# A change to a kernel

A Trainium2 kernel in raw Bass. Each change is traced through the code before it is run; then its result is given, and at the end why.

## The inputs

From the reference program:

~~~python
kernel_name = 'mk_cond_resid_d4_seqx_r2_3bbf1d'
~~~

The reference program's inputs, by name, type and shape:

~~~text
x: float32 [128, 128, 2048]
cond_128: float32 [128, 128]
fside_S_0: float32 [128]
L0_cond_weight: float32 [128, 32, 9]
L0_cond_c_weight: float32 [128, 128]
L1_cond_W0: float32 [128, 128]
L1_cond_b0: float32 [128]
L1_cond_W1: float32 [128, 128]
L1_cond_b1: float32 [128]
L1_cond_W2: float32 [128, 8]
L1_cond_b2: float32 [8]
L1_cond_weight: float32 [8, 128, 128, 1]
L1_cond_bias_k: float32 [8, 128]
L2_cond_weight: float32 [128, 32, 9]
L2_cond_c_weight: float32 [128, 128]
L3_cond_W0: float32 [128, 128]
L3_cond_b0: float32 [128]
L3_cond_W1: float32 [128, 128]
L3_cond_b1: float32 [128]
L3_cond_W2: float32 [128, 8]
L3_cond_b2: float32 [8]
L3_cond_weight: float32 [8, 128, 128, 1]
L3_cond_bias_k: float32 [8, 128]
~~~

## The kernel

This version passes the check below. Parts that the changes do not touch are left out, as marked.

~~~python
from contextlib import ExitStack
import concourse.bass as bass
from concourse import mybir
F32 = mybir.dt.float32
ALU = mybir.AluOpType
ACT = mybir.ActivationFunctionType
AX = mybir.AxisListType
P = 128
GROUPS = 4
CG = P // GROUPS
PH = 4
PAR = 2
BLOCK = PH * PAR
BANK = 512
PB = 2
PRODUCTS = 4
SPREAD = 4
WARMING = 8
EYE_ROW = 1
ONLY_EVEN, BOTH, SIGNED, ONLY_ODD = range(PRODUCTS)
PROD_ORDER = (BOTH, SIGNED, ONLY_EVEN, ONLY_ODD)
A, B_HALF = 0, 1
LOWER, UPPER = slice(0, P // 2), slice(P // 2, P)
LEADING, TRAILING = (0, 1), (2, 3)
CONV_SIGNALS = 8
COPIES = 3
def conditioned_layers(nc, x, wide, bias_k, b2, experts, expert_rows, conv_w, out):
    B, C, L = x.shape
    PAIRS = B // PB
    EXPERTS = bias_k.shape[0]
    R = L // BLOCK
    ROW = R + 1
    XROW = L + BLOCK
    T = PB * ROW
    HALF = PH * T + 1
    SLICE = P * P // PH
    SETS = SLICE // BANK
    LEAD = 2
    assert C == P and B == P and PB * R == BANK and PAR * R == BANK and PAIRS > 4
    mix_dram = [nc.dram_tensor(f"mix_dram{m}", (B, P * P), F32).ap() for m in range(2)]
    with ExitStack() as ctx:
        def sb(name, shape, dtype=F32):
            return ctx.enter_context(nc.sbuf_tensor(name, shape, dtype))
        def sem(name):
            return ctx.enter_context(nc.semaphore(name))
        xin = sb("xin", [P, PB * XROW])
        x2 = sb("x2", [P, PAR * HALF])
# ... lines 48 to 51 left out
        outb = sb("outb", [P, PB, L])
# ... lines 53 to 55 left out
        bias_now = sb("bias_now", [P, (LEAD + 1) * PB, 2])
# ... lines 57 to 64 left out
        psum = ctx.enter_context(nc.psum_tensor("psum", [P, 2, 4, BANK], F32))
# ... lines 66 to 76 left out
        AHEAD = 14
        home_of = [j % len(homes) for j in range(AHEAD)] + [4, 5]
        LAST_IN_SHARED, LAST_IN_Y = ((8, 9), (10, 11)), ((6, 7), (14, 15))
        ATT_BANK = ((A, 0), (B_HALF, 3))
        wide_at = [0]
        def field(cols):
            wide_at[0] += cols
            return wide_sb[:, wide_at[0] - cols:wide_at[0]]
# ... lines 85 to 113 left out
        agg_pe = sem("agg_pe")
        agg_taken = {"act": sem("agg_taken_act"), "dve": sem("agg_taken_dve")}
        agg_stored = [sem(f"agg_stored{j}") for j in range(2 * SETS)]
        picked = sem("picked")
        x_loaded = sem("x_loaded")
        diff_ready = [sem(f"diff_ready{v}") for v in range(2)]
        conv_done = [sem(f"conv_done{v}") for v in range(2)]
        shared_ready = [sem(f"shared_ready{v}") for v in range(2)]
        sums_taken = [sem(f"sums_taken{v}") for v in range(2)]
        y_ready = [sem(f"y_ready{v}") for v in range(2)]
        mix_loaded = [sem(f"mix_loaded{m}") for m in range(2)]
        mix_done = [sem(f"mix_done{m}") for m in range(2)]
        x2_ready = sem("x2_ready")
        out_ready = sem("out_ready")
        out_stored = [sem(f"out_stored{b}") for b in range(PB)]
        SMALL_LOADS = 16 * 2
        MIX_LOADS = 16 * PH
        def half_of(j):
            return A if j < 2 else 1 - j % 2 if j < AHEAD else j % 2
        BY_DVE = (2, 4)
        def taken(j):
            who = "dve" if j in BY_DVE else "act"
            return agg_taken[who], sum((k in BY_DVE) == (j in BY_DVE) for k in range(j + 1))
        def same_home_before(j):
            return max(k for k in range(j) if home_of[k] == home_of[j])
        def load_x_on(queue, n):
            for b in range(PB):
                queue.dma_start(xin[:, b * XROW + PH:b * XROW + PH + L], x[PB * n + b]).then_inc(x_loaded, 16)
        def load_mix_on(queue, m, n, home=None):
            home = m if home is None else home
            src = mix_dram[m].rearrange("b (g i o) -> i b g o", g=GROUPS, i=CG)
            for r in range(PH):
                queue.dma_start(mixw[home][CG * r:CG * (r + 1)], src[:, bass.ds(PB * n, PB)]
                                ).then_inc(mix_loaded[home], 16)
        def whole(i):
            return isinstance(i, int)
        def pipeline(eng, step):
            step(0)
            step(1)
            with nc.Fori(2, PAIRS - 2, engines=[eng.engine], hint_back_edge=True) as i:
                step(i)
            for i in range(PAIRS - 2, PAIRS + 2):
                step(i)
        def has_front(i):
            return not (whole(i) and i >= PAIRS)
        def has_middle(i):
            return not (whole(i) and not 1 <= i <= PAIRS)
        def has_back(i):
            return not (whole(i) and i < 2)
        def has_next(i):
            return not (whole(i) and i + 1 >= PAIRS)
        def diff_of(v, kind):
            if v == 0:
                return diff0[:, PROD_ORDER.index(kind)]
            return {BOTH: diff2[:, 0], SIGNED: diff2[:, 1], ONLY_EVEN: diff0[:, 0], ONLY_ODD: diff0[:, 1]}[kind]
        block = ctx.enter_context(nc.Block())
        @block.sync
        def _(sp):
            def load_taps(v):
                for d, into in enumerate((prod_w[v][:, ONLY_EVEN], centre_taps[v], prod_w[v][:, ONLY_ODD])):
                    sp.dma_start(into, conv_w[v][:, d]).then_inc(taps_loaded[v], 16)
            def load_rows(m):
                sp.wait_ge(rows_clear[m], 1)
                for at, given in ((slice(0, P, SPREAD), slice(0, P // SPREAD)),
                                  (slice(EYE_ROW, P, CG), slice(P // SPREAD, P // SPREAD + PH))):
                    into = rows[m][at, :].rearrange("q (n c) -> q n c", n=SETS)
                    sp.dma_start(into, expert_rows[m][:, given].rearrange("n q c -> q n c")
                                 ).then_inc(rows_loaded[m], 16)
            def columns_of(m, j):
                return mix_dram[m].rearrange("b (r c) -> b r c", r=PH)[:, :, j * BANK:(j + 1) * BANK]
            sp.wait_ge(par_loaded, 16)
            load_rows(0)
            load_taps(0)
            load_x_on(sp, 0)
            load_rows(1)
            load_taps(1)
            def store_agg(j):
                m, part = divmod(j, SETS)
                sp.wait_ge(*taken(j))
                sp.dma_start(columns_of(m, part), homes[home_of[j]]).then_inc(agg_stored[j], 16)
            for j in range(AHEAD):
                store_agg(j)
            def step(i):
                if whole(i) and i == 0:
                    for j in range(AHEAD, 2 * SETS):
                        store_agg(j)
                if whole(i) and i == 1:
                    for j in range(SETS, 2 * SETS):
                        sp.wait_ge(agg_stored[j], 16)
                    sp.wait_ge(taps_ready, 2)
                    load_mix_on(sp, 1, 0)
                if whole(i) and i == PAIRS:
                    sp.wait_ge(mix_done[0], PB * PAIRS)
                    load_mix_on(sp, 1, PAIRS - 1, home=0)
                if has_back(i):
                    for b in range(PB):
                        if whole(i) and i == PAIRS + 1 and b == PB - 1:
                            for part in range(2):
                                sp.wait_ge(out_ready, PB * PAIRS + part)
                                at = slice(part * L // 2, (part + 1) * L // 2)
                                sp.dma_start(out[B - 1, :, at], outb[:, b, at]).then_inc(out_stored[b], 16)
                            continue
                        sp.wait_ge(out_ready, PB * (i - 2) + b + 1)
                        sp.dma_start(out[PB * (i - 2) + b], outb[:, b, :]).then_inc(out_stored[b], 16)
                    if has_front(i):
                        sp.wait_ge(mix_done[1], PB * (i - 1))
                        load_mix_on(sp, 1, i - 1)
                if not (whole(i) and i + 2 >= PAIRS):
                    sp.wait_ge(diff_ready[0], PRODUCTS * (i + 2))
                    load_x_on(sp, i + 2)
                if has_next(i):
                    sp.wait_ge(mix_done[0], PB * (i + 1))
                    load_mix_on(sp, 0, i + 1)
            pipeline(sp, step)
            for b in range(PB):
                sp.wait_ge(out_stored[b], 16 * (PAIRS + b))
        @block.gpsimd
        def _(pool):
            pool.memset(rows[1], 0.0).then_inc(rows_clear[1], 1)
            for b in range(PB):
                pool.memset(xin[:, b * XROW:b * XROW + PH], 0.0)
                e = pool.memset(xin[:, b * XROW + PH + L:(b + 1) * XROW], 0.0)
            e.then_inc(edges_clear, 1)
            pool.memset(x2[:], 0.0).then_inc(x2_clear, 1)
            pool.wait_ge(par_loaded, 16)
            step = [0]
            def done(ins):
                step[0] += 1
                ins.then_inc(taps_step, 1)
                pool.wait_ge(taps_step, step[0])
            for v in range(2):
                middle = centre_taps[v]
                w = prod_w[v]
                pool.wait_ge(taps_loaded[v], 16 * 3)
                for s in range(PH):
                    centre = middle[:, s, CG * s:CG * (s + 1)]
                    pool.tensor_tensor(centre, centre, small_eye, ALU.add)
                done(pool.tensor_tensor(w[:, SIGNED], w[:, ONLY_EVEN], w[:, ONLY_ODD], ALU.add))
                pool.tensor_scalar(middle, middle, 0.5, None, ALU.mult)
                done(pool.tensor_scalar(w[:, SIGNED], w[:, SIGNED], 0.5, None, ALU.mult))
                done(pool.tensor_tensor(w[:, BOTH], w[:, SIGNED], middle, ALU.add))
                pool.tensor_tensor(w[:, SIGNED], middle, w[:, SIGNED], ALU.subtract).then_inc(taps_ready, 1)
        @block.tensor
        def _(pe):
# ... lines 258 to 262 left out
            for m in range(2):
                pe.matmul(psum[:, A, m, 0:B], par[m]["w0"], emb_sb, start=True, stop=True).then_inc(mlp_pe, 1)
            for v in range(2):
                pe.matmul(psum[:, A, 2 + v, 0:B], ctx_sb[v], emb_sb, start=True, stop=True).then_inc(ctx_pe, 1)
            for m in range(2):
                pe.wait_ge(mlp_act, 1 + m)
                pe.matmul(psum[:, A, m, 0:B], par[m]["w1"], hid[m]["h"][:], start=True, stop=True).then_inc(mlp_pe, 1)
            pe.wait_ge(small_loaded, SMALL_LOADS)
            for m in range(2):
# ... lines 272 to 284 left out
            def bias_through_experts(m):
                pe.wait_ge(experts_loaded[m], 16)
                for n in range(2):
                    mm = pe.matmul(psum[:, B_HALF, 2 * m + n, :], hid[m]["beta"][:],
                                   expert_sb[m][:, PH * n:PH * (n + 1), :], start=True, stop=True)
                mm.then_inc(through_pe, 1)
            def finish_bias(m):
                pe.wait_ge(blended, m + 1)
                into = psum[:, B_HALF, 2 * m, 0:B]
                pe.matmul(into, hid[m]["h"][:], eye_sb, start=True, stop=False)
                pe.matmul(into, eye_sb, hid[m]["beta"][:], start=False, stop=False)
                pe.matmul(into, bias_k_sb[:, m, :], hid[m]["att_t"][0:CG, :], start=False, stop=True
                          ).then_inc(bias_pe, 1)
            def aggregate(m, j, half):
                for r in range(PH):
                    mm = pe.matmul(psum[:, half, r, :], hid[m]["att_t"][CG * r:CG * (r + 1), :],
                                   rows[m][CG * r:CG * (r + 1), j * BANK:(j + 1) * BANK],
                                   start=True, stop=True)
                mm.then_inc(agg_pe, 1)
# ... lines 304 to 311 left out
            finish_bias(0)
            finish_bias(1)
            pe.wait_ge(bias_ready, 2)
            aggregate(0, 2, half_of(2))
            for j in range(3, AHEAD):
                if j == SETS:
                    pe.wait_ge(rows_loaded[1], 16 * 2)
                pe.wait_ge(*taken(j - 2))
                aggregate(j // SETS, j % SETS, half_of(j))
            def conv_tile(v, kind, half, s, g, cols, start=False, stop=False):
                at = slice(CG * g, CG * (g + 1))
                moving = diff_of(v, kind).rearrange("p (s b m) -> p s b m", s=PH, b=PB)[at, s, :, 0:R]
                return pe.matmul(psum[cols, half, g, :], prod_w[v][at, kind, s, cols], moving,
                                 start=start, stop=stop, skip_group_check=True)
            def wide_set(v, kind, half, s, groups, start=False, stop=False):
                for g in groups:
                    for cols in (LOWER, UPPER):
                        mm = conv_tile(v, kind, half, s, g, cols, start, stop)
                return mm
            def divided_set(v, s, groups, halves):
                for g in groups:
                    mm = conv_tile(v, ONLY_EVEN, halves[0], s, g, LOWER, stop=s == 1)
                    other = conv_tile(v, ONLY_ODD, halves[1], s + 2, g, UPPER)
                return mm
            def conv(v, n, a_free, b_free, diffs, late, halves=(A, B_HALF)):
                A, B_HALF = halves
                sem_a, count_a = a_free
                pe.wait_ge(taps_ready, v + 1)
                pe.wait_ge(diff_ready[v], diffs[0])
                pe.wait_ge(sem_a, count_a)
                wide_set(v, BOTH, A, 0, LEADING, start=True)
                late()
                wide_set(v, BOTH, A, 1, LEADING)
                wide_set(v, BOTH, A, 0, TRAILING, start=True)
                wide_set(v, BOTH, A, 2, LEADING)
                wide_set(v, BOTH, A, 1, TRAILING)
                wide_set(v, BOTH, A, 3, LEADING).then_inc(conv_done[v], 1)
                wide_set(v, BOTH, A, 2, TRAILING)
                sem_b, count_b = b_free
                pe.wait_ge(diff_ready[v], diffs[1])
                pe.wait_ge(sem_b, count_b)
                wide_set(v, SIGNED, B_HALF, 0, LEADING, start=True)
                wide_set(v, BOTH, A, 3, TRAILING).then_inc(conv_done[v], 1)
                for s in range(1, PH):
                    mm = wide_set(v, SIGNED, B_HALF, s, LEADING)
                    if s == PH - 1:
                        mm.then_inc(conv_done[v], 1)
                    wide_set(v, SIGNED, B_HALF, s - 1, TRAILING, start=s == 1)
                pe.wait_ge(diff_ready[v], diffs[2])
                pe.wait_ge(shared_ready[v], COPIES * n + 1)
                wide_set(v, ONLY_EVEN, A, 3, LEADING)
                wide_set(v, SIGNED, B_HALF, 3, TRAILING).then_inc(conv_done[v], 1)
                wide_set(v, ONLY_EVEN, A, 2, LEADING)
                wide_set(v, ONLY_EVEN, A, 3, TRAILING)
                pe.wait_ge(shared_ready[v], COPIES * n + 2)
                divided_set(v, 0, LEADING, halves)
                wide_set(v, ONLY_EVEN, A, 2, TRAILING)
                divided_set(v, 1, LEADING, halves).then_inc(conv_done[v], 1)
                pe.wait_ge(shared_ready[v], COPIES * n + 3)
                divided_set(v, 0, TRAILING, halves)
                wide_set(v, ONLY_ODD, B_HALF, 0, LEADING)
                divided_set(v, 1, TRAILING, halves).then_inc(conv_done[v], 1)
                wide_set(v, ONLY_ODD, B_HALF, 1, LEADING, stop=True).then_inc(conv_done[v], 1)
                wide_set(v, ONLY_ODD, B_HALF, 0, TRAILING)
            def conv_tail(v, half=B_HALF):
                wide_set(v, ONLY_ODD, half, 1, TRAILING, stop=True).then_inc(conv_done[v], 1)
            def mix_set(m, half, b, g, rows_at, home=None):
                home = m if home is None else home
                for r in rows_at:
                    at = slice(CG * r, CG * (r + 1))
                    for cols in (LOWER, UPPER):
                        mm = pe.matmul(psum[cols, half, r, :], mixw[home][at, b, g, cols], y[home][at, :, g, b, :],
                                       start=g == 0, stop=g == GROUPS - 1)
                return mm
            def mix(m, n, a_free, a_free_trailing, b_free, late):
                pe.wait_ge(y_ready[m], 2 * n + 2)
                pe.wait_ge(mix_loaded[m], MIX_LOADS * (n + 1))
                pe.wait_ge(*a_free)
                mix_set(m, A, 0, 0, LEADING)
                late()
                mix_set(m, A, 0, 1, LEADING)
                pe.wait_ge(*a_free_trailing)
                mix_set(m, A, 0, 0, TRAILING)
                for g in range(2, GROUPS):
                    mix_set(m, A, 0, g, LEADING)
                    mix_set(m, A, 0, g - 1, TRAILING)
                pe.wait_ge(*b_free)
                mix_set(m, B_HALF, 1, 0, LEADING)
                mix_set(m, A, 0, GROUPS - 1, TRAILING).then_inc(mix_done[m], 1)
                for g in range(1, GROUPS):
                    mix_set(m, B_HALF, 1, g, LEADING)
                    mix_set(m, B_HALF, 1, g - 1, TRAILING)
            def half_mix(b, home, late):
                mix_set(1, b, b, 0, LEADING, home)
                late()
                for g in range(1, GROUPS):
                    mix_set(1, b, b, g, LEADING, home)
                    mix_set(1, b, b, g - 1, TRAILING, home)
            def half_mix_tail(b, home):
                mix_set(1, b, b, GROUPS - 1, TRAILING, home).then_inc(mix_done[1], 1)
            def mix_tail(m):
                mix_set(m, B_HALF, 1, GROUPS - 1, TRAILING).then_inc(mix_done[m], 1)
            def nothing():
                pass
            def front(i):
                if whole(i) and i == 0:
                    conv(0, 0, taken(AHEAD - 1), taken(AHEAD - 2), (1, 2, 4), nothing)
                else:
                    conv(0, i, (x2_ready, PB * (i - 1) + 1), (x2_ready, PB * (i - 1) + 2),
                         (PRODUCTS * i + (1 if whole(i) and i == 1 else 3),
                          PRODUCTS * i + (2 if whole(i) and i == 1 else 4), PRODUCTS * i + 4), lambda: mix_tail(0))
            def last(i):
                n = i - 2
                if has_front(i):
                    mix(1, n, (sums_taken[0], COPIES * i + 1), (sums_taken[0], COPIES * i + 2),
                        (sums_taken[0], COPIES * i + 3), lambda: conv_tail(0))
            def last_two():
                n = PAIRS - 1
                pe.wait_ge(y_ready[1], 2 * n)
                pe.wait_ge(mix_loaded[1], MIX_LOADS * n)
                pe.wait_ge(x2_ready, PB * PAIRS - 1)
                half_mix(0, 1, lambda: mix_tail(0))
                conv(1, n, (x2_ready, PB * PAIRS), (out_ready, PB * (n - 1) + 1),
                     (PRODUCTS * n + 1, PRODUCTS * n + 2, PRODUCTS * n + 4), lambda: half_mix_tail(0, 1),
                     halves=(B_HALF, A))
                pe.wait_ge(sums_taken[1], COPIES * n + 2)
                half_mix(1, 1, lambda: conv_tail(1, A))
                pe.wait_ge(y_ready[1], 2 * PAIRS)
                pe.wait_ge(mix_loaded[0], MIX_LOADS * (PAIRS + 1))
                half_mix(0, 0, lambda: half_mix_tail(1, 1))
                pe.wait_ge(out_ready, PB * n)
                half_mix(1, 0, lambda: half_mix_tail(0, 0))
                half_mix_tail(1, 0)
            def middle(i):
                n = i - 1
                diffs = (PRODUCTS * n + 1, PRODUCTS * n + 2, PRODUCTS * n + 4)
                if has_back(i):
                    conv(1, n, (out_ready, PB * (i - 2) + 1), (out_ready, PB * (i - 2) + 2), diffs,
                         lambda: mix_tail(1))
                else:
                    conv(1, n, (sums_taken[0], COPIES * i + 2), (sums_taken[0], COPIES * i + 3), diffs,
                         lambda: conv_tail(0))
            def first_mix(i):
                if whole(i) and i == 0:
                    mix(0, 0, taken(AHEAD), taken(AHEAD), taken(AHEAD + 1), nothing)
                else:
                    mix(0, i, (sums_taken[1], COPIES * (i - 1) + 1), (sums_taken[1], COPIES * (i - 1) + 2),
                        (sums_taken[1], COPIES * (i - 1) + 3), lambda: conv_tail(1))
            def step(i):
                if has_front(i):
                    front(i)
                if whole(i) and i == 0:
                    conv_tail(0)
                    for j in range(AHEAD, 2 * SETS):
                        pe.wait_ge(sums_taken[0], 2 + j - AHEAD)
                        aggregate(j // SETS, j % SETS, half_of(j))
                if whole(i) and i >= PAIRS:
                    if i == PAIRS:
                        last_two()
                    return
                if has_back(i):
                    last(i)
                if has_middle(i):
                    middle(i)
                if has_front(i):
                    first_mix(i)
            pipeline(pe, step)
        @block.scalar
        def _(act):
# ... lines 481 to 488 left out
            for layer, (bias, hout) in enumerate((("b0", "h"), ("b1", "h1"))):
                for m in range(2):
                    act.wait_ge(mlp_pe, 2 * layer + m + 1)
                    nc.scalar.activation(hid[m][hout][:], psum[:, A, m, 0:B], ACT.Gelu,
                                         bias=par[m][bias]).then_inc(mlp_act, 1)
            for m in range(2):
                act.wait_ge(max_ready, 1 + m)
                nc.scalar.activation(hid[m]["exp"][:], psum[:, A, 2 + m, 0:EXPERTS], ACT.Exp, bias=hid[m]["nmax"][:],
                                     accum_out=hid[m]["sum"][:]).then_inc(mlp_act, 1)
            def take_agg(j):
                act.wait_ge(agg_pe, j + 1)
                if j >= len(homes):
                    act.wait_ge(agg_stored[same_home_before(j)], 16)
                nc.scalar.copy(homes[home_of[j]], psum[:, half_of(j), :, :]).then_inc(agg_taken["act"], 1)
            for j in range(AHEAD):
                if j not in BY_DVE:
                    take_agg(j)
                if j == AHEAD - 1:
                    act.wait_ge(diff_ready[0], PRODUCTS)
                    load_x_on(act, 1)
            act.wait_ge(taps_ready, 1)
# ... lines 510 to 512 left out
            def all_stored(sets):
                for j in sets:
                    act.wait_ge(agg_stored[j], 16)
            def take_sums(v, n, halves=(A, B_HALF), home=None):
                A, B_HALF = halves
                home = v if home is None else home
                done = CONV_SIGNALS * n
                if not (whole(n) and n == 0):
                    act.wait_ge(y_ready[v], 2 * n)
                else:
                    all_stored(LAST_IN_SHARED[v])
                act.wait_ge(conv_done[v], done + 2)
                nc.scalar.copy(shared[v][:, 0], psum[:, A, :, :]).then_inc(shared_ready[v], 1)
                into = y[home][:].rearrange("p j g b m -> p j g (b m)")
                act.wait_ge(conv_done[v], done + 3)
                nc.scalar.copy(shared[v][:, 1, 0:2], psum[:, B_HALF, 0:2, :]).then_inc(shared_ready[v], 1)
                act.wait_ge(conv_done[v], done + 4)
                nc.scalar.copy(shared[v][:, 1, 2:4], psum[:, B_HALF, 2:4, :]).then_inc(shared_ready[v], 1)
                if whole(n) and n == 0:
                    all_stored(LAST_IN_Y[v])
                act.wait_ge(conv_done[v], done + 5)
                nc.scalar.copy(into[:, 0, 0:2], psum[:, A, 0:2, :]).then_inc(sums_taken[v], 1)
                act.wait_ge(conv_done[v], done + 6)
                nc.scalar.copy(into[:, 0, 2:4], psum[:, A, 2:4, :]).then_inc(sums_taken[v], 1)
                act.wait_ge(conv_done[v], done + 8)
                nc.scalar.copy(into[:, 1], psum[:, B_HALF, :, :]).then_inc(sums_taken[v], 1)
            def give_out(i, b, parts=1):
                n = i - 2
                act.wait_ge(mix_done[1], PB * n + b + 1)
                if not (whole(i) and i == 2):
                    act.wait_ge(out_stored[b], 16 * n)
                for part in range(parts):
                    at = slice(part * R // parts, (part + 1) * R // parts)
                    nc.scalar.activation(
                        outb[:, b, :].rearrange("p (m j r) -> p m j r", j=PAR, r=PH)[:, at],
                        psum[:, b, :, :].rearrange("p r (j m) -> p m j r", j=PAR)[:, at], ACT.Identity,
                        bias=bias_now[:, b, 1:2]).then_inc(out_ready, 1)
            def step(i):
                if not (whole(i) and i == 0):
                    if has_middle(i):
                        act.wait_ge(x2_ready, PB * i)
                    else:
                        act.wait_ge(out_ready, PB * (i - 2))
                act.wait_ge(bias_ready, 2)
                nc.scalar.copy(bias_now[:], bias_table[:, bass.ds(PB * i, (LEAD + 1) * PB), :]).then_inc(picked, 1)
                act.wait_ge(picked, i + 1)
                if has_front(i):
                    take_sums(0, i)
                if whole(i) and i == 0:
                    for j in range(AHEAD, 2 * SETS):
                        take_agg(j)
                if whole(i) and i >= PAIRS:
                    give_out(i, 0)
                    if i == PAIRS:
                        take_sums(1, PAIRS - 1, halves=(B_HALF, A), home=0)
                        give_out(i, 1)
                    else:
                        give_out(i, 1, parts=2)
                    return
                if has_back(i):
                    for b in range(PB):
                        give_out(i, b)
                if has_middle(i):
                    take_sums(1, i - 1)
                if has_front(i):
                    if whole(i) and i == 0:
                        act.wait_ge(x2_clear, 1)
                    for b in range(PB):
                        act.wait_ge(mix_done[0], PB * i + b + 1)
                        into = x2[:].rearrange("p (j c) -> p j c", j=PAR)[:, :, 0:PH * T]
                        into = into.rearrange("p j (r b m) -> p j r b m", r=PH, b=PB)[:, :, :, b, 0:R]
                        nc.scalar.activation(into, psum[:, b, :, :].rearrange("p r (j m) -> p j r m", j=PAR),
                                             ACT.Identity, bias=bias_now[:, 2 * PB + b, 0:1]).then_inc(x2_ready, 1)
            pipeline(act, step)
        @block.vector
        def _(dve):
            chain = [0]
            def link(ins):
                chain[0] += 1
                ins.then_inc(dve_step, 1)
                dve.wait_ge(dve_step, chain[0])
            def diff_of_xin(n, kinds):
                dve.wait_ge(x_loaded, 16 * PB * (n + 1))
                eighths = xin[:].rearrange("p (m c) -> p c m", c=BLOCK)
                at = [eighths[:, PH * (q % 2):PH * (q % 2 + 1), q // 2:q // 2 + T - 1] for q in range(4)]
                make_diffs(0, at, kinds, lambda kind: diff_of(0, kind).rearrange(
                    "p (s c) -> p s c", s=PH)[:, :, 0:T - 1])
            def diff_of_x2(n, kinds):
                dve.wait_ge(x2_ready, PB * (n + 1))
                size = PH * T - 1
                at = [x2[:, start:start + size] for start in (HALF - 1, 0, HALF, 1)]
                make_diffs(1, at, kinds, lambda kind: diff_of(1, kind)[:, 0:size])
            def make_diffs(v, at, kinds, into):
                for kind in kinds:
                    in0, in1, op = {ONLY_EVEN: (at[0], at[2], ALU.subtract), BOTH: (at[1], at[2], ALU.add),
                                    SIGNED: (at[2], at[1], ALU.subtract), ONLY_ODD: (at[3], at[1], ALU.subtract)}[kind]
                    nc.vector.tensor_tensor(into(kind), in0, in1, op).then_inc(diff_ready[v], 1)
            nc.vector.memset(hid[0]["att_t"][:], 0.0).then_inc(blank, 1)
            nc.vector.memset(ones[:], 1.0)
            nc.vector.memset(bias_k_sb[:], 0.0).then_inc(filled, 1)
            nc.vector.memset(rows[0], 0.0).then_inc(rows_clear[0], 1)
            for m in range(2):
                link(nc.vector.memset(hid[m]["att"][:], 0.0))
                link(nc.vector.memset(hid[m]["att"][:, 0, EYE_ROW:EYE_ROW + 1], 1.0))
            nc.vector.memset(bias_table[:, 0:LEAD * PB, :], 0.0)
            link(nc.vector.memset(bias_table[:, LEAD * PB + B:, :], 0.0))
            dve.wait_ge(par_loaded, 16)
            for v in range(2):
                dve.wait_ge(ctx_pe, v + 1)
                nc.vector.tensor_scalar(hid[v]["beta"][:], psum[:, A, 2 + v, 0:B], fside_sb, None, ALU.add
                                        ).then_inc(beta_ready, 1)
            for m in range(2):
                dve.wait_ge(mlp_pe, 5 + m)
                nc.vector.tensor_reduce(hid[m]["nmax"][:], psum[:, A, 2 + m, 0:EXPERTS], AX.X, ALU.max,
                                        negate=True).then_inc(max_ready, 1)
            for m in range(2):
                h = hid[m]
                dve.wait_ge(mlp_act, 5 + m)
                link(nc.vector.reciprocal(h["inv"][:], h["sum"][:]))
                nc.vector.tensor_scalar(h["att"][:, :, 0], h["exp"][:], h["inv"][:], None, ALU.mult).then_inc(att_ready, 1)
            for m in range(2):
                dve.wait_ge(mlp_pe, 7 + m)
                half, bank = ATT_BANK[m]
                nc.vector.tensor_copy(hid[m]["att_t"][:], psum[:, half, bank, 0:B]).then_inc(att_t_ready, 1)
            for m in range(2):
                dve.wait_ge(through_pe, m + 1)
                link(nc.vector.tensor_tensor(
                    weighted[m], psum[:, B_HALF, 2 * m:2 * m + 2, :].rearrange("p n (k o) -> p (n k) o", o=P),
# ... lines 641 to 643 left out
            for m in range(2):
                dve.wait_ge(bias_pe, m + 1)
                nc.vector.tensor_copy(bias_table[:, LEAD * PB:LEAD * PB + B, m], psum[:, B_HALF, 2 * m, 0:B]
                                      ).then_inc(bias_ready, 1)
            for j in BY_DVE:
                dve.wait_ge(agg_pe, j + 1)
                nc.vector.tensor_copy(homes[home_of[j]], psum[:, half_of(j), :, :]).then_inc(agg_taken["dve"], 1)
            dve.wait_ge(edges_clear, 1)
            diff_of_xin(0, (BOTH, SIGNED, ONLY_EVEN, ONLY_ODD))
            def outputs(v, n, home=None):
                home = v if home is None else home
                flat = y[home][:].rearrange("p j g b m -> p j (g b m)")
                kept = shared[v][:].rearrange("p j g c -> p j (g c)")
                dve.wait_ge(shared_ready[v], COPIES * n + 3)
                dve.wait_ge(sums_taken[v], COPIES * n + 2)
                nc.vector.tensor_tensor(flat[:, 0], flat[:, 0], kept[:, 1], ALU.subtract).then_inc(y_ready[v], 1)
                dve.wait_ge(sums_taken[v], COPIES * n + 3)
                nc.vector.tensor_tensor(flat[:, 1], flat[:, 1], kept[:, 0], ALU.add).then_inc(y_ready[v], 1)
            def step(i):
                if has_middle(i):
                    diff_of_x2(i - 1, (BOTH, SIGNED))
                    if has_front(i):
                        dve.wait_ge(conv_done[0], CONV_SIGNALS * i + 2)
                    diff_of_x2(i - 1, (ONLY_EVEN,))
                    if has_front(i):
                        dve.wait_ge(conv_done[0], CONV_SIGNALS * i + 4)
                    diff_of_x2(i - 1, (ONLY_ODD,))
                if has_front(i):
                    outputs(0, i)
                if whole(i) and i == 0:
                    dve.wait_ge(conv_done[0], CONV_SIGNALS)
                    diff_of_xin(1, (BOTH, SIGNED, ONLY_EVEN, ONLY_ODD))
                elif has_next(i):
                    dve.wait_ge(conv_done[0], CONV_SIGNALS * i + 8)
                    diff_of_xin(i + 1, (ONLY_EVEN, ONLY_ODD))
                    if has_middle(i):
                        dve.wait_ge(conv_done[1], CONV_SIGNALS * (i - 1) + 6)
                    diff_of_xin(i + 1, (BOTH,))
                    if has_middle(i):
                        dve.wait_ge(conv_done[1], CONV_SIGNALS * i)
                    diff_of_xin(i + 1, (SIGNED,))
                if has_middle(i):
                    outputs(1, i - 1, 0 if whole(i) and i == PAIRS else 1)
            pipeline(dve, step)
def kernel(x, cond_128, fside_S_0, L0_cond_weight, L0_cond_c_weight, L1_cond_W0, L1_cond_b0, L1_cond_W1, L1_cond_b1,
           L1_cond_W2, L1_cond_b2, L1_cond_weight, L1_cond_bias_k, L2_cond_weight, L2_cond_c_weight, L3_cond_W0,
           L3_cond_b0, L3_cond_W1, L3_cond_b1, L3_cond_W2, L3_cond_b2, L3_cond_weight, L3_cond_bias_k):
    import numpy as np
    import concourse.bacc as bacc
    from concourse.bass_utils import run_bass_kernel_spmd
    nc = bacc.Bacc("TRN2", target_bir_lowering=False, num_devices=1)
    arrays = {}
    def give(name, a):
        a = np.ascontiguousarray(a)
        arrays[name] = a
        return nc.dram_tensor(name, a.shape, mybir.dt.from_np(a.dtype), kind="ExternalInput").ap()
    def blocks(w):
        w = np.asarray(w)
        o, c, k = w.shape
        pad = k // 2
        w = w.reshape(o // c, c, c, k).transpose(0, 2, 3, 1)
        t = np.zeros((o // c, c, 3, 4, 4, c), np.float32)
        for d in range(3):
            for s in range(4):
                for r in range(4):
                    tap = 4 * (d - 1) + s - r + pad
                    if 0 <= tap < k:
                        t[:, :, d, s, r] = w[:, :, tap]
        return t.reshape(o, 3, 4, 4 * c)
    def expert_rows(w, eye):
        w = np.asarray(w)[..., 0].transpose(0, 2, 1)
        w = w.reshape(w.shape[0], 4, 8, -1).transpose(2, 1, 0, 3).reshape(8, 4 * w.shape[0], -1)
        return np.concatenate([w, eye.reshape(4, 8, -1).transpose(1, 0, 2)], axis=1)
    def expert_matrices(w):
        return np.asarray(w)[..., 0].transpose(2, 0, 1)
    def col(a):
        return np.asarray(a).reshape(-1, 1)
    x = np.asarray(x)
    p = x.shape[1]
    eye = np.eye(p, dtype=np.float32)
    small = np.eye(p // 4, dtype=np.float32)
    wide = [np.asarray(cond_128).T, eye, np.concatenate([small] * 4), col(fside_S_0),
            np.asarray(L0_cond_c_weight).T, np.asarray(L2_cond_c_weight).T,
            L1_cond_W0, L1_cond_W1, L1_cond_W2, col(L1_cond_b0), col(L1_cond_b1),
            L3_cond_W0, L3_cond_W1, L3_cond_W2, col(L3_cond_b0), col(L3_cond_b1)]
    args = {
        "x": give("x", x),
        "wide": give("wide", np.concatenate([np.asarray(a) for a in wide], axis=1)),
        "bias_k": give("bias_k", np.stack([np.asarray(L1_cond_bias_k), np.asarray(L3_cond_bias_k)], axis=1)),
        "b2": give("b2", np.stack([np.asarray(L1_cond_b2), np.asarray(L3_cond_b2)])[None]),
        "experts": [give("experts_1", expert_matrices(L1_cond_weight)),
                    give("experts_3", expert_matrices(L3_cond_weight))],
        "expert_rows": [give("expert_rows_1", expert_rows(L1_cond_weight, eye)),
                        give("expert_rows_3", expert_rows(L3_cond_weight, eye))],
        "conv_w": [give("conv_w0", blocks(L0_cond_weight)), give("conv_w2", blocks(L2_cond_weight))],
        "out": nc.dram_tensor("out", x.shape, F32, kind="ExternalOutput").ap(),
    }
    conditioned_layers(nc, **args)
    r = run_bass_kernel_spmd(nc, [arrays], core_ids=[0])
    return r.results[0]["out"]
~~~

## The check

Each version is built for the chip and then run in the instruction-level simulator with its race detector on. The run must end, and the outputs must be finite and agree with the reference within bounds. A version can fail by a data race, a semaphore race, a deadlock, NaN or inf, wrong values, a read of memory that it has not written, or a refusal by the build. The simulator fills memory that was never written with NaN and refuses most reads of bytes that still belong to an earlier tile.

## Change 1, to the kernel above

~~~diff
--- before.py
+++ after.py
@@ -124,6 +124,8 @@
         mix_loaded = [sem(f"mix_loaded{m}") for m in range(2)]
         mix_done = [sem(f"mix_done{m}") for m in range(2)]
         x2_ready = sem("x2_ready")
+        x2_upper = sem("x2_upper")
+        out_upper = sem("out_upper")
         out_ready = sem("out_ready")
         out_stored = [sem(f"out_stored{b}") for b in range(PB)]
         SMALL_LOADS = 16 * 2
@@ -166,6 +168,13 @@
             if v == 0:
                 return diff0[:, PROD_ORDER.index(kind)]
             return {BOTH: diff2[:, 0], SIGNED: diff2[:, 1], ONLY_EVEN: diff0[:, 0], ONLY_ODD: diff0[:, 1]}[kind]
+        def x2_of(b, phases):
+            into = x2[:].rearrange("p (j c) -> p j c", j=PAR)[:, :, 0:PH * T]
+            into = into.rearrange("p j (r b m) -> p j r b m", r=PH, b=PB)[:, :, phases, b, 0:R]
+            return into, psum[:, b, :, :].rearrange("p r (j m) -> p j r m", j=PAR)[:, :, phases]
+        def out_of(b, phases):
+            return (outb[:, b, :].rearrange("p (m j r) -> p m j r", j=PAR, r=PH)[:, :, :, phases],
+                    psum[:, b, :, :].rearrange("p r (j m) -> p m j r", j=PAR)[:, :, :, phases])
         block = ctx.enter_context(nc.Block())
         @block.sync
         def _(sp):
@@ -208,10 +217,9 @@
                 if has_back(i):
                     for b in range(PB):
                         if whole(i) and i == PAIRS + 1 and b == PB - 1:
-                            for part in range(2):
-                                sp.wait_ge(out_ready, PB * PAIRS + part)
-                                at = slice(part * L // 2, (part + 1) * L // 2)
-                                sp.dma_start(out[B - 1, :, at], outb[:, b, at]).then_inc(out_stored[b], 16)
+                            sp.wait_ge(out_ready, PB * PAIRS)
+                            sp.wait_ge(out_upper, 1)
+                            sp.dma_start(out[B - 1, :, L // 2:L], outb[:, b, L // 2:L]).then_inc(out_stored[b], 16)
                             continue
                         sp.wait_ge(out_ready, PB * (i - 2) + b + 1)
                         sp.dma_start(out[PB * (i - 2) + b], outb[:, b, :]).then_inc(out_stored[b], 16)
@@ -318,6 +326,8 @@
                     pe.wait_ge(rows_loaded[1], 16 * 2)
                 pe.wait_ge(*taken(j - 2))
                 aggregate(j // SETS, j % SETS, half_of(j))
+            def nothing():
+                pass
             def conv_tile(v, kind, half, s, g, cols, start=False, stop=False):
                 at = slice(CG * g, CG * (g + 1))
                 moving = diff_of(v, kind).rearrange("p (s b m) -> p s b m", s=PH, b=PB)[at, s, :, 0:R]
@@ -333,7 +343,7 @@
                     mm = conv_tile(v, ONLY_EVEN, halves[0], s, g, LOWER, stop=s == 1)
                     other = conv_tile(v, ONLY_ODD, halves[1], s + 2, g, UPPER)
                 return mm
-            def conv(v, n, a_free, b_free, diffs, late, halves=(A, B_HALF)):
+            def conv(v, n, a_free, b_free, diffs, late, halves=(A, B_HALF), second=nothing):
                 A, B_HALF = halves
                 sem_a, count_a = a_free
                 pe.wait_ge(taps_ready, v + 1)
@@ -343,6 +353,7 @@
                 late()
                 wide_set(v, BOTH, A, 1, LEADING)
                 wide_set(v, BOTH, A, 0, TRAILING, start=True)
+                second()
                 wide_set(v, BOTH, A, 2, LEADING)
                 wide_set(v, BOTH, A, 1, TRAILING)
                 wide_set(v, BOTH, A, 3, LEADING).then_inc(conv_done[v], 1)
@@ -401,18 +412,19 @@
                 for g in range(1, GROUPS):
                     mix_set(m, B_HALF, 1, g, LEADING)
                     mix_set(m, B_HALF, 1, g - 1, TRAILING)
-            def half_mix(b, home, late):
+            def half_mix(b, home, late, second=nothing):
                 mix_set(1, b, b, 0, LEADING, home)
                 late()
-                for g in range(1, GROUPS):
+                mix_set(1, b, b, 1, LEADING, home)
+                second()
+                mix_set(1, b, b, 0, TRAILING, home)
+                for g in range(2, GROUPS):
                     mix_set(1, b, b, g, LEADING, home)
                     mix_set(1, b, b, g - 1, TRAILING, home)
             def half_mix_tail(b, home):
                 mix_set(1, b, b, GROUPS - 1, TRAILING, home).then_inc(mix_done[1], 1)
             def mix_tail(m):
                 mix_set(m, B_HALF, 1, GROUPS - 1, TRAILING).then_inc(mix_done[m], 1)
-            def nothing():
-                pass
             def front(i):
                 if whole(i) and i == 0:
                     conv(0, 0, taken(AHEAD - 1), taken(AHEAD - 2), (1, 2, 4), nothing)
@@ -431,14 +443,15 @@
                 pe.wait_ge(mix_loaded[1], MIX_LOADS * n)
                 pe.wait_ge(x2_ready, PB * PAIRS - 1)
                 half_mix(0, 1, lambda: mix_tail(0))
+                pe.wait_ge(x2_upper, 1)
                 conv(1, n, (x2_ready, PB * PAIRS), (out_ready, PB * (n - 1) + 1),
-                     (PRODUCTS * n + 1, PRODUCTS * n + 2, PRODUCTS * n + 4), lambda: half_mix_tail(0, 1),
-                     halves=(B_HALF, A))
-                pe.wait_ge(sums_taken[1], COPIES * n + 2)
-                half_mix(1, 1, lambda: conv_tail(1, A))
-                pe.wait_ge(y_ready[1], 2 * PAIRS)
+                     (PRODUCTS * n + 1, PRODUCTS * n + 3, PRODUCTS * n + 5), lambda: half_mix_tail(0, 1),
+                     halves=(B_HALF, A), second=lambda: pe.wait_ge(diff_ready[1], PRODUCTS * n + 2))
+                pe.wait_ge(sums_taken[1], COPIES * n + 1)
+                half_mix(1, 1, lambda: conv_tail(1, A), lambda: pe.wait_ge(sums_taken[1], COPIES * n + 2))
+                pe.wait_ge(y_ready[1], 2 * n + 3)
                 pe.wait_ge(mix_loaded[0], MIX_LOADS * (PAIRS + 1))
-                half_mix(0, 0, lambda: half_mix_tail(1, 1))
+                half_mix(0, 0, lambda: half_mix_tail(1, 1), lambda: pe.wait_ge(y_ready[1], 2 * n + 4))
                 pe.wait_ge(out_ready, PB * n)
                 half_mix(1, 0, lambda: half_mix_tail(0, 0))
                 half_mix_tail(1, 0)
@@ -534,23 +547,26 @@
                 nc.scalar.copy(into[:, 0, 0:2], psum[:, A, 0:2, :]).then_inc(sums_taken[v], 1)
                 act.wait_ge(conv_done[v], done + 6)
                 nc.scalar.copy(into[:, 0, 2:4], psum[:, A, 2:4, :]).then_inc(sums_taken[v], 1)
+                if whole(n) and v == 1 and n == PAIRS - 1:
+                    act.wait_ge(conv_done[v], done + 7)
+                    nc.scalar.copy(into[:, 1, 0:2], psum[:, B_HALF, 0:2, :]).then_inc(sums_taken[v], 1)
+                    act.wait_ge(conv_done[v], done + 8)
+                    nc.scalar.copy(into[:, 1, 2:4], psum[:, B_HALF, 2:4, :]).then_inc(sums_taken[v], 1)
+                    return
                 act.wait_ge(conv_done[v], done + 8)
                 nc.scalar.copy(into[:, 1], psum[:, B_HALF, :, :]).then_inc(sums_taken[v], 1)
-            def give_out(i, b, parts=1):
+            def give_out(i, b, phases=slice(0, PH)):
                 n = i - 2
                 act.wait_ge(mix_done[1], PB * n + b + 1)
                 if not (whole(i) and i == 2):
                     act.wait_ge(out_stored[b], 16 * n)
-                for part in range(parts):
-                    at = slice(part * R // parts, (part + 1) * R // parts)
-                    nc.scalar.activation(
-                        outb[:, b, :].rearrange("p (m j r) -> p m j r", j=PAR, r=PH)[:, at],
-                        psum[:, b, :, :].rearrange("p r (j m) -> p m j r", j=PAR)[:, at], ACT.Identity,
-                        bias=bias_now[:, b, 1:2]).then_inc(out_ready, 1)
+                nc.scalar.activation(*out_of(b, phases), ACT.Identity, bias=bias_now[:, b, 1:2]).then_inc(out_ready, 1)
             def step(i):
                 if not (whole(i) and i == 0):
                     if has_middle(i):
                         act.wait_ge(x2_ready, PB * i)
+                        if whole(i) and i == PAIRS:
+                            act.wait_ge(x2_upper, 1)
                     else:
                         act.wait_ge(out_ready, PB * (i - 2))
                 act.wait_ge(bias_ready, 2)
@@ -567,7 +583,10 @@
                         take_sums(1, PAIRS - 1, halves=(B_HALF, A), home=0)
                         give_out(i, 1)
                     else:
-                        give_out(i, 1, parts=2)
+                        give_out(i, 1, phases=slice(0, PH // 2))
+                        act.wait_ge(out_ready, PB * PAIRS)
+                        act.wait_ge(out_upper, 1)
+                        act.dma_start(out[B - 1, :, 0:L // 2], outb[:, 1, 0:L // 2]).then_inc(out_stored[1], 16)
                     return
                 if has_back(i):
                     for b in range(PB):
@@ -579,10 +598,9 @@
                         act.wait_ge(x2_clear, 1)
                     for b in range(PB):
                         act.wait_ge(mix_done[0], PB * i + b + 1)
-                        into = x2[:].rearrange("p (j c) -> p j c", j=PAR)[:, :, 0:PH * T]
-                        into = into.rearrange("p j (r b m) -> p j r b m", r=PH, b=PB)[:, :, :, b, 0:R]
-                        nc.scalar.activation(into, psum[:, b, :, :].rearrange("p r (j m) -> p j r m", j=PAR),
-                                             ACT.Identity, bias=bias_now[:, 2 * PB + b, 0:1]).then_inc(x2_ready, 1)
+                        phases = slice(0, PH // 2 if whole(i) and i == PAIRS - 1 and b == 1 else PH)
+                        nc.scalar.activation(*x2_of(b, phases), ACT.Identity, bias=bias_now[:, 2 * PB + b, 0:1]
+                                             ).then_inc(x2_ready, 1)
             pipeline(act, step)
         @block.vector
         def _(dve):
@@ -655,12 +673,49 @@
                 flat = y[home][:].rearrange("p j g b m -> p j (g b m)")
                 kept = shared[v][:].rearrange("p j g c -> p j (g c)")
                 dve.wait_ge(shared_ready[v], COPIES * n + 3)
+                if whole(n) and v == 1 and n == PAIRS - 1:
+                    mid = GROUPS // 2 * BANK
+                    dve.wait_ge(sums_taken[v], COPIES * n + 1)
+                    nc.vector.tensor_tensor(flat[:, 0, 0:mid], flat[:, 0, 0:mid], kept[:, 1, 0:mid], ALU.subtract
+                                            ).then_inc(y_ready[v], 1)
+                    dve.wait_ge(sums_taken[v], COPIES * n + 2)
+                    nc.vector.tensor_tensor(flat[:, 0, mid:], flat[:, 0, mid:], kept[:, 1, mid:], ALU.subtract
+                                            ).then_inc(y_ready[v], 1)
+                    dve.wait_ge(sums_taken[v], COPIES * n + 3)
+                    nc.vector.tensor_tensor(flat[:, 1, 0:mid], flat[:, 1, 0:mid], kept[:, 0, 0:mid], ALU.add
+                                            ).then_inc(y_ready[v], 1)
+                    dve.wait_ge(sums_taken[v], COPIES * n + 4)
+                    nc.vector.tensor_tensor(flat[:, 1, mid:], flat[:, 1, mid:], kept[:, 0, mid:], ALU.add
+                                            ).then_inc(y_ready[v], 1)
+                    return
                 dve.wait_ge(sums_taken[v], COPIES * n + 2)
                 nc.vector.tensor_tensor(flat[:, 0], flat[:, 0], kept[:, 1], ALU.subtract).then_inc(y_ready[v], 1)
                 dve.wait_ge(sums_taken[v], COPIES * n + 3)
                 nc.vector.tensor_tensor(flat[:, 1], flat[:, 1], kept[:, 0], ALU.add).then_inc(y_ready[v], 1)
+            def last_diffs():
+                n = PAIRS - 1
+                dve.wait_ge(mix_done[0], PB * PAIRS)
+                dve.wait_ge(picked, PAIRS)
+                nc.vector.tensor_scalar(*x2_of(1, slice(PH // 2, PH)), bias_now[:, 2 * PB + 1, 0:1], None, ALU.add
+                                        ).then_inc(x2_upper, 1)
+                dve.wait_ge(x2_ready, PB * PAIRS)
+                size, mid = PH * T - 1, PH // 2 * T
+                for at in (slice(0, mid), slice(mid, size)):
+                    if at.start:
+                        dve.wait_ge(x2_upper, 1)
+                    nc.vector.tensor_tensor(diff_of(1, BOTH)[:, at], x2[:, at], x2[:, HALF + at.start:HALF + at.stop],
+                                            ALU.add).then_inc(diff_ready[1], 1)
+                diff_of_x2(n, (SIGNED, ONLY_EVEN, ONLY_ODD))
+            def last_out():
+                dve.wait_ge(mix_done[1], PB * PAIRS)
+                dve.wait_ge(picked, PAIRS + 2)
+                dve.wait_ge(out_stored[1], 16 * (PAIRS - 1))
+                nc.vector.tensor_scalar(*out_of(1, slice(PH // 2, PH)), bias_now[:, 1, 1:2], None, ALU.add
+                                        ).then_inc(out_upper, 1)
             def step(i):
-                if has_middle(i):
+                if whole(i) and i == PAIRS:
+                    last_diffs()
+                elif has_middle(i):
                     diff_of_x2(i - 1, (BOTH, SIGNED))
                     if has_front(i):
                         dve.wait_ge(conv_done[0], CONV_SIGNALS * i + 2)
@@ -684,6 +739,8 @@
                     diff_of_xin(i + 1, (SIGNED,))
                 if has_middle(i):
                     outputs(1, i - 1, 0 if whole(i) and i == PAIRS else 1)
+                if whole(i) and i == PAIRS + 1:
+                    last_out()
             pipeline(dve, step)
 def kernel(x, cond_128, fside_S_0, L0_cond_weight, L0_cond_c_weight, L1_cond_W0, L1_cond_b0, L1_cond_W1, L1_cond_b1,
            L1_cond_W2, L1_cond_b2, L1_cond_weight, L1_cond_bias_k, L2_cond_weight, L2_cond_c_weight, L3_cond_W0,
~~~

### Trace

1. The hunks, in order.
- New semaphores `x2_upper` and `out_upper`.
- New helpers `x2_of` and `out_of`: views of `x2`/`outb` and `psum[:, b]`, sliced by phase r (r is the bank within a half).
- SP: the last store becomes one DMA of columns L//2:L, gated by `out_ready` and `out_upper`.
- PE: `nothing` moves up; `conv` and `half_mix` gain a `second` hook; `last_two` has new waits and counts.
- ACT `take_sums`: the last copy of v=1, n=PAIRS-1 is split in two. `give_out` takes phases. Step PAIRS waits on `x2_upper`, and step PAIRS+1 issues a DMA. The last `x2` write covers phases 0:2.
- DVE: `outputs` is split in four for the last pair; `last_diffs` and `last_out` are added.

2. Constants. B=128, PB=2, so PAIRS=64. R=256, ROW=257, T=514, HALF=2057, SETS=8. The changed branches require whole i or n, so the `Fori` body (i from 2 to 61) keeps its old paths. In trips 0, 1 and 30, ACT writes all four phases, `outputs` does two ops, and `second` is `nothing`. `half_mix` keeps its order: g0 L, late, g1 L, g0 T, g2 L, g1 T, g3 L, g2 T. The name `nothing` is defined before the default arguments use it.

3. Do DVE and ACT collide in PSUM when the last `x2` is made? ACT at i=63, b=1 reads `psum[:, 1]` phases 0:2, banks 0 and 1 of that half. DVE reads phases 2:4, banks 2 and 3. The Trainium skill's PSUM page makes the collision unit bank × quadrant, so these are apart. DVE first waits `mix_done[0]` >= 128, raised by `mix_tail(0)` inside PE's `half_mix(0, 1, ...)`. The rest of that call writes half 0 only. PE's next write into half 1 is in `conv`, after `pe.wait_ge(x2_upper, 1)` and `x2_ready` >= 128. Half 0 was free at `x2_ready` >= 127, when ACT's b=0 read finished. No conflict arises.

4. Can `x2_upper` close a cycle? DVE must finish step 63, including `outputs(1, 62)`. That needs `sums_taken[1]` = 189, which needs `conv_done[1]` = 504, from `conv_tail(1)` in `first_mix(63)`. All of it precedes `last_two`. `picked` >= 64 comes from ACT's step 63 copy. ACT step 64 waits on `x2_upper`, whose inputs are all earlier. PE has issued `mix_tail(0)` before its own wait. There is no cycle.

5. Is `bias_now` stable for DVE? At step 63, `bias_now[:, 5, 0:1]` is the value ACT uses for b=1. ACT overwrites it at step 64 only after `act.wait_ge(x2_upper, 1)`. `last_out` waits `picked` >= 66, the step 65 copy, and uses `bias_now[:, 1, 1:2]`, the same scalar as ACT. No later copy exists, so both reads hold.

6. Is overwriting upper `x2` safe against old readers? DVE's differences for n=62 raise `diff_ready[1]` to 252; PE waits for that in `conv(1, 62)` and later raises `mix_done[0]` to 128, which DVE waits for. The chain orders the write after the reads by semaphores, not by queue order. The same chain covers rewriting `diff2` and `diff0`: their `conv(0, 63)` and `conv(1, 62)` readers precede the last `mix_done[0]` increment on PE, where the skill has matmuls complete in program order.

7. Ranges of the split BOTH. mid=1028, size=2055. The first op reads `x2[:, 0:1028]` and `x2[:, 2057:3085]`, phases 0 and 1 of each parity. The second reads 1028:2055 and 3085:4112, after the `x2_upper` wait that covers DVE's own write. `x2_ready` >= 128 covers ACT's writes. The SIGNED, EVEN and ODD ops follow both waits. The skill warns that program order on DVE does not make a read after write safe; the explicit wait closes this.

8. Counts in `conv(1, 63)`. `diff_ready[1]` starts at 252: BOTH low 253, BOTH high 254, SIGNED 255, EVEN 256, ODD 257. The waits are 253, `second` 254, 255 and 257. Before `second`, only s=0 and s=1 are read, columns 0:1028. s=2 comes after it. The counts match.

9. `take_sums` with halves (B_HALF, A): its local A is half 1, its local B half 0. `sums_taken[1]` becomes 190 (half 1 banks 0,1), 191 (half 1 banks 2,3), 192 (half 0 banks 0,1), 193 (half 0 banks 2,3). Does `conv_done` = 511 mean half 0 banks 0,1 are final? The seventh signal is on `ONLY_ODD, B_HALF, 1, LEADING, stop=True`. Later PE writes to half 0 are TRAILING until the next mix, so ACT's read of banks 0,1 meets PE only in banks 2,3. The copy at 192 is sound, and the one at 193 follows signal 512 from `conv_tail(1, A)`.

10. PE reuse. `half_mix(1, 1, ...)` writes half 1 banks 0,1 after 190 and banks 2,3 after `second` at 191. Inside it, `conv_tail(1, A)` raises 512 before `second`, whose 191 needs only signal 510, so it does not block. `half_mix(0, 0, ...)` waits `y_ready[1]` >= 129, then 130.

11. `outputs(1, 63, 0)`: `y_ready[1]` starts at 126. The subtractions give 127 and 128, the additions 129 and 130, each after the `sums_taken` copy of exactly its range (mid=1024, two groups of 512). At 129, y[0] holds all of j=0 and groups 0,1 of j=1; PE reads g=0 and g=1 before `second`. 129 implies 192, so half 0 banks 0,1 are free; 130 implies 193 for banks 2,3. ACT's writes into y[0] follow `mix_tail(0)`, its last earlier reader, since conv signals after it are awaited.

12. Last output. Both engines wait `mix_done[1]` >= 128, PE's final matmul group. ACT reads half 1 banks 0,1, DVE banks 2,3. In `outb[:, 1]` with (m j r), ACT writes r 0,1 and DVE r 2,3: interleaved, with no shared byte. Would a race check by bounding range object? The printed code does not say how it compares strides; by bytes they are disjoint. Reuse of `outb` is covered on both by `out_stored[1]` >= 1008.

13. Store counts. `out_stored[1]` is 63*16=1008, then one DMA from SP and one from ACT, total 1040, the final wait 16*65. No wait sits between 1008 and 1040. Both 1008 waits precede both DMAs, because each DMA waits on `out_ready` >= 128 and `out_upper`. Two queues add to it, but only the full sum is awaited. The two column halves are disjoint and together fill the row; each reads both phase groups after both waits.

14. Operand legality. `tensor_scalar` has one fp32 PSUM input, an SBUF [P,1] scalar and an SBUF fp32 output. The views are [P,2,2,256] and [P,256,2,2], three free dims, with equal shapes on both sides. DVE may read PSUM at this dtype. ACT issuing a DMA is allowed as HWDGE.

15. Weighing. No failing count, missing wait or cycle was found. The riskiest new access is PE's write into half 1 in the last `conv`, while DVE may still read banks 2,3; `pe.wait_ge(x2_upper, 1)` closes it. What remains is how interleaved `outb` writes and a two-queue semaphore are judged. The forecast is that the version passes.

Verdict before the run: it passes the check (chance of passing: 87 in 100).

### Result

The version passed the check. It also gave the right result on a Trainium2 chip.

## Why change 1 passed

A near version failed with a data race:

~~~text
PsumBankConflict: PSUM bank conflict (core 0): Activation READ(psum) and the earlier DVE READ(psum) both use PSUM bank 4, partitions 0-31, and nothing orders them: the earlier instruction is DVE instruction #801 and engine Activation is only synchronized with DVE instructions through #800.
[cut]
~~~

From that version to this one:

~~~diff
--- before.py
+++ after.py
@@ -173,7 +173,7 @@
             into = into.rearrange("p j (r b m) -> p j r b m", r=PH, b=PB)[:, :, phases, b, 0:R]
             return into, psum[:, b, :, :].rearrange("p r (j m) -> p j r m", j=PAR)[:, :, phases]
-        def out_of(b, at):
-            return (outb[:, b, :].rearrange("p (m j r) -> p m j r", j=PAR, r=PH)[:, at],
-                    psum[:, b, :, :].rearrange("p r (j m) -> p m j r", j=PAR)[:, at])
+        def out_of(b, phases):
+            return (outb[:, b, :].rearrange("p (m j r) -> p m j r", j=PAR, r=PH)[:, :, :, phases],
+                    psum[:, b, :, :].rearrange("p r (j m) -> p m j r", j=PAR)[:, :, :, phases])
         block = ctx.enter_context(nc.Block())
         @block.sync
@@ -218,4 +218,5 @@
                     for b in range(PB):
                         if whole(i) and i == PAIRS + 1 and b == PB - 1:
+                            sp.wait_ge(out_ready, PB * PAIRS)
                             sp.wait_ge(out_upper, 1)
                             sp.dma_start(out[B - 1, :, L // 2:L], outb[:, b, L // 2:L]).then_inc(out_stored[b], 16)
@@ -555,10 +556,10 @@
                 act.wait_ge(conv_done[v], done + 8)
                 nc.scalar.copy(into[:, 1], psum[:, B_HALF, :, :]).then_inc(sums_taken[v], 1)
-            def give_out(i, b, at=slice(0, R)):
+            def give_out(i, b, phases=slice(0, PH)):
                 n = i - 2
                 act.wait_ge(mix_done[1], PB * n + b + 1)
                 if not (whole(i) and i == 2):
                     act.wait_ge(out_stored[b], 16 * n)
-                nc.scalar.activation(*out_of(b, at), ACT.Identity, bias=bias_now[:, b, 1:2]).then_inc(out_ready, 1)
+                nc.scalar.activation(*out_of(b, phases), ACT.Identity, bias=bias_now[:, b, 1:2]).then_inc(out_ready, 1)
             def step(i):
                 if not (whole(i) and i == 0):
@@ -583,6 +584,7 @@
                         give_out(i, 1)
                     else:
-                        give_out(i, 1, at=slice(0, R // 2))
+                        give_out(i, 1, phases=slice(0, PH // 2))
                         act.wait_ge(out_ready, PB * PAIRS)
+                        act.wait_ge(out_upper, 1)
                         act.dma_start(out[B - 1, :, 0:L // 2], outb[:, 1, 0:L // 2]).then_inc(out_stored[1], 16)
                     return
@@ -709,5 +711,5 @@
                 dve.wait_ge(picked, PAIRS + 2)
                 dve.wait_ge(out_stored[1], 16 * (PAIRS - 1))
-                nc.vector.tensor_scalar(*out_of(1, slice(R // 2, R)), bias_now[:, 1, 1:2], None, ALU.add
+                nc.vector.tensor_scalar(*out_of(1, slice(PH // 2, PH)), bias_now[:, 1, 1:2], None, ALU.add
                                         ).then_inc(out_upper, 1)
             def step(i):
~~~

The easiest place to break is the last output, where ACT and DVE now empty the same PSUM half at once. Both are released by the same count: ACT waits `mix_done[1]` >= PB * 63 + 2 = 128, and `last_out` waits PB * PAIRS = 128. Nothing orders one read against the other, so they must use different banks. `out_of` ensures that by slicing r, which is the bank index: `[:, :, :, phases]` gives ACT banks 0 and 1 of half 1, and DVE banks 2 and 3.

The near version sliced m instead, with `[:, at]`. Each engine then read half the columns of all four banks. Its message names that case: ACT and DVE both READ bank 4, which is half 1, bank 0, and ACT is synchronized with DVE only through #800, while the read is #801. The pair is therefore the last `give_out` against `last_out`. The rule comes from the message and from the PSUM page: two engines in one bank × quadrant collide, reads against reads and disjoint columns included.

Slicing by phase makes each engine write into both column halves of `outb`. Each store therefore needs both signals: SP gained the `out_ready` wait and ACT the `out_upper` wait. Omitting either was not run.

The trace in hindsight. The forecast was right. Step 12 decided it: ACT on banks 0 and 1, DVE on banks 2 and 3, both after `mix_done[1]` >= 128. Step 3 makes the same argument for `x2`. Step 13 supplies the double waits before both stores. Recounted: `diff_ready[1]` 253 to 257, `sums_taken[1]` 190 to 193, `y_ready[1]` 127 to 130, `out_stored[1]` 1008 to 1040. The pass settles two open doubts as far as the checker goes: the interleaved `outb` writes and the two-queue count awaited only at its full sum. The declarations of `diff0`, `diff2`, `y` and `shared` are among the left-out lines; steps 6 to 11 rest on the printed views of them and on their not overlapping.

To carry over. When a PSUM evacuation over the same partitions is split between ScalarE and VectorE with nothing ordering the two, check that the sliced axis is the bank index, since disjoint columns of one bank × quadrant still collide. Then check that every store of the interleaved result waits for both engines.
